# A change to a kernel

A Trainium2 kernel in raw Bass. Each change is traced through the code before it is run; then its result is given, and at the end why.

## The inputs

From the reference program:

~~~python
kernel_name = 'mk_vit_tower_cls_d1_tok_img512_r4_966690'
~~~

The reference program's inputs, by name, type and shape:

~~~text
x: float32 [8, 3, 224, 224]
cls_tok: float32 [1, 1, 128]
L0_tok_W: float32 [128, 48]
L0_tok_b: float32 [128]
L0_tok_cls: float32 [1, 1, 128]
L0_attn_Wqkv: float32 [384, 128]
L0_attn_bqkv: float32 [384]
L0_attn_Wproj: float32 [128, 128]
L0_attn_bproj: float32 [128]
L0_ffn_Wg: float32 [128, 16]
L0_ffn_bg: float32 [16]
L0_ffn_We: float32 [16, 128, 128]
L0_ffn_be: float32 [16, 128]
~~~

## The kernel

This version passes the check below.

~~~python
from contextlib import ExitStack
import concourse.bass as bass
from concourse import mybir
F32 = mybir.dt.float32
BF16 = mybir.dt.bfloat16
U32 = mybir.dt.uint32
ALU = mybir.AluOpType
ACT = mybir.ActivationFunctionType
AX = mybir.AxisListType
ds = bass.ds
B = 8
IMG, PATCH = 224, 4
GRID = IMG // PATCH
NP_ = GRID * GRID
N = NP_ + 2
C = 128
FEAT = 3 * PATCH * PATCH
HEADS, HD = 8, 16
GH = B * HEADS
EXPERTS = 16
P = 128
NT = -(-N // P)
LAST = N - P * (NT - 1)
GROUPS = [(g, min(4, NT - 4 * g)) for g in range(-(-NT // 4))]
NG = len(GROUPS)
EPS = 1e-5
SCALE = HD ** -0.5
THETA = 10000.0
CW = 448
NC = N // CW
CHUNKS = [(c * CW, CW if c < NC - 1 else N - CW * (NC - 1)) for c in range(NC)]
CMAX = CHUNKS[-1][1]
UNITS = [(0, 512, 2, 256), (1024, 512, 2, 256), (N - 1092, 364, 3, 273)]
NU = len(UNITS)
UMAX = 1092
OFF = [0, 256, 512]
OW = 512 + 273
UPH = NU * NT
UPI = UPH * HEADS
A_KINDS = ["embed", "turn", "value", "query", "key"]
A_PIECES = [(kind, i) for kind in A_KINDS for i in range(NG)]
NA = len(A_PIECES)
C_PIECES = ([("project", i) for i in range(NG)] + [("turn", i) for i in range(NG)] +
            [("route", 0), ("gate", 0)] + [("expert", i) for i in range(NG)])
NCP = len(C_PIECES)
A_AT = {h: dict(zip((2, 5, 8, 11, 14, 17, 20), range(NG * h, NG * h + NG))) for h in range(5)}
C_AT = {5: dict(zip((5, 8, 11, 14, 17, 20, 22), range(0, NG))),
        6: dict(zip((2, 5, 8, 11, 14, 17, 20, 22), range(NG, 2 * NG + 1))),
        7: dict(zip((3, 7, 9, 12, 14, 17, 20, 22), range(2 * NG + 1, NCP)))}
MAXIMA_AT = (5, 1)
NMAX = 7
WMAX = 449
MAX_AT = [min(c * (WMAX - 1), N - WMAX) for c in range(NMAX)]
AGG_STEPS = 16
C_STEPS = AGG_STEPS + 2 + 1 + NG + 2 + 2
MPI = HEADS * NT * NMAX
Q_ROWS = [0, 1, 2, 0, 1, 0]
K_ROWS = [0, 0, 0, 1, 1, 2]
PAIRS = len(Q_ROWS)
KR = PAIRS * HD
SHIFT_ROWS = 2
KS = KR + SHIFT_ROWS
NSH = NT * P
LOADS = 2 * PAIRS + 1
SAFE = 60.0
def wait_apart(engine, sem, count, passed):
    engine.wait_ge(sem, count)
    engine.sem_inc(passed, 1)
def rows_of(t):
    return LAST if t == NT - 1 else P
def vit_tower(nc, io, out):
    def dram(name, shape, dt=F32):
        return nc.dram_tensor(name, shape, dt, kind="Internal").ap()
    qk_s = dram("qk_scratch", (B, 2, 3, C, N), BF16)
    h_s = dram("h_scratch", (B, P, NT, C))
    v_s = dram("v_scratch", (B, P, HEADS, NT, HD))
    o_s = dram("o_scratch", (GH, P, OW))
    shift_s = dram("shift_scratch", (GH, SHIFT_ROWS, NSH), BF16)
    o_img = o_s.rearrange("(b h) (j i d) w -> b h j i d w", b=B, j=4, i=2)
    def following(b, k=1):
        return nc.s_assert_within(b + k, k, B - 1, skip_runtime_bounds_check_because="the If around it sees to it")
    def previous(b):
        return nc.s_assert_within(b - 1, 0, B - 2, skip_runtime_bounds_check_because="the If around it sees to it")
    ctx = ExitStack()
    with ctx:
        def sb(name, shape, dt=F32):
            return ctx.enter_context(nc.sbuf_tensor(name, shape, dt))
        def sem(name):
            return ctx.enter_context(nc.semaphore(name))
        WE = sb("WE", [3 + FEAT, C])
        WQK = sb("WQK", [C, 2, C])
        BQK = sb("BQK", [C, 2])
        WV = sb("WV", [C, C])
        BV = sb("BV", [P, C])
        COS = sb("COS", [C, N])
        SIN = sb("SIN", [C, N])
        ident = sb("ident", [P, P])
        WP = sb("WP", [C, C])
        BP = sb("BP", [P, C])
        WG = sb("WG", [C, EXPERTS])
        BG = sb("BG", [1, EXPERTS])
        ones = sb("ones", [1, P])
        WROW = sb("WROW", [C, 2, C])
        HSUM = sb("HSUM", [C, HEADS])
        sq = sb("sq", [C, C])
        ss = sb("ss", [C, 2])
        nrm = sb("nrm", [C, 2])
        ab = sb("ab", [C, 2])
        bound = sb("bound", [C, 4])
        hq = sb("hq", [1, 3 * HEADS])
        flag = sb("flag", [1, 1], U32)
        DX = sb("DX", [C, N])
        XS, DEN = DX[0:3 + FEAT, :], DX
        H = sb("H", [P, NT, C])
        XN = sb("XN", [P, NT, C])
        XNT = sb("XNT", [C, N])
        VRES = sb("VRES", [P, NT * C])
        V = VRES[:, :].rearrange("p (h t d) -> p h t d", h=HEADS, d=HD)
        H1 = VRES[:, :].rearrange("p (t c) -> p t c", c=C)
        KQM = VRES[:, :].bitcast(BF16)
        KM, QM = KQM[0:KR, 0:N], KQM[0:KR, N:2 * N]
        PARTS = sb("PARTS", [C, 2 * 3 * N], BF16)
        NUM = PARTS[:, 0:2 * N].bitcast(F32)
        def part(side, p, s, w):
            at = (3 * side + p) * N + s
            return PARTS[:, at:at + w]
        STATS = sb("STATS", [P, NT, 6])
        MV = sb("MV", [P, NT, 2])
        RSTD = sb("RSTD", [P, NT])
        NEWT = sb("NEWT", [P, NT])
        QB = sb("QB", [C, CMAX])
        QSH = sb("QSH", [C, CMAX])
        QF = sb("QF", [C, CMAX])
        RF = sb("RF", [C, CMAX])
        MXC = sb("MXC", [P, NMAX])
        MX = sb("MX", [P, NT])
        NM = sb("NM", [P, NT])
        NHL = sb("NHL", [P, SHIFT_ROWS, NT], BF16)
        part_sum = sb("part_sum", [C, NG])
        mean = sb("mean", [C, 1])
        logits = sb("logits", [1, EXPERTS])
        top = sb("top", [1, 8])
        topi = sb("topi", [1, 8], U32)
        negm = sb("negm", [1, 1])
        ex = sb("ex", [1, EXPERTS])
        den = sb("den", [1, 1])
        gate = sb("gate", [1, 1])
        gcol = sb("gcol", [P, 1])
        gb = sb("gb", [P, C])
        WS = sb("WS", [C, C])
        BS = sb("BS", [1, C])
        KA = [sb(f"KA{i}", [KS, N], BF16) for i in range(2)]
        QA = [sb(f"QA{i}", [KS, N], BF16) for i in range(2)]
        VH = [sb(f"VH{i}", [P, NT, HD]) for i in range(2)]
        VST = [sb(f"VST{i}", [P, 2 * HD]) for i in range(2)]
        E = [sb(f"E{u}", [P, UMAX]) for u in range(NU)]
        OB = [sb(f"OB{i}", [P, OW]) for i in range(2)]
        S = [ctx.enter_context(nc.psum_tensor(f"S{i}", [P, 3, 512], F32)) for i in range(2)]
        PO = [ctx.enter_context(nc.psum_tensor(f"PO{i}", [P, 512], F32)) for i in range(2)]
        weights_in = sem("weights_in")
        consts = sem("consts")
        zeros_ready = sem("zeros_ready")
        shift_zeroed = sem("shift_zeroed")
        bound_step = sem("bound_step")
        exp_loaded = sem("exp_loaded")
        passed = sem("passed")
        pixels_in = sem("pixels_in")
        a_issued = sem("a_issued")
        a_drained = sem("a_drained")
        a_chain = sem("a_chain")
        xn_ready = sem("xn_ready")
        parts_ready = sem("parts_ready")
        h_stored = sem("h_stored")
        v_stored = sem("v_stored")
        qk_stored = sem("qk_stored")
        m_loaded = sem("m_loaded")
        m_scored = sem("m_scored")
        m_reduced = sem("m_reduced")
        m_chain = sem("m_chain")
        m_split = sem("m_split")
        m_stored = sem("m_stored")
        qk_in = [sem(f"qk_in{i}") for i in range(2)]
        v_in = [sem(f"v_in{i}") for i in range(2)]
        scores = sem("scores")
        probs = sem("probs")
        used = sem("used")
        v_staged = sem("v_staged")
        o_out = [sem(f"o_out{i}") for i in range(2)]
        o_stored = [sem(f"o_stored{i}") for i in range(2)]
        num_in = sem("num_in")
        h_in = sem("h_in")
        c_issued = sem("c_issued")
        c_drained = sem("c_drained")
        c_chain = sem("c_chain")
        attn_ready = sem("attn_ready")
        xn2_ready = sem("xn2_ready")
        routed = sem("routed")
        ex_done = sem("ex_done")
        expert_in = sem("expert_in")
        out_stored = sem("out_stored")
        block = ctx.enter_context(nc.Block())
        @block.sync
        def _(sp):
            for s, v in ((scores, 1), (used, 4), (v_staged, 1), (o_out[0], 1), (o_out[1], 1), (o_stored[0], 16),
                         (o_stored[1], 16), (attn_ready, 1), (out_stored, 64), (m_reduced, 1), (m_stored, 32),
                         (num_in, 24 * 16), (h_in, 16), (c_issued, NCP), (c_drained, NCP), (c_chain, C_STEPS),
                         (xn2_ready, NG), (routed, 4), (ex_done, 1), (expert_in, 32)):
                sp.sem_inc(s, v)
            def load_pixels(a):
                sp.dma_start(XS[0:3, :], io["indicators"]).then_inc(pixels_in, 16)
                sp.dma_start(XS[3:3 + FEAT, :], io["pixels"][a]).then_inc(pixels_in, 16)
            load_pixels(0)
            for dst, src in ((WE[:], io["w_embed"]), (ident[:], io["ident"]), (WROW[:], io["w_row"]),
                             (BQK[:], io["b_qk"]), (HSUM[:], io["head_sum"]), (WV[:], io["w_v"]),
                             (BV[:], io["b_v"].partition_broadcast(P)), (WQK[:], io["w_qk"]),
                             (COS[:], io["cos"]), (SIN[:], io["sin"]), (WP[:], io["w_proj"]),
                             (BP[:], io["b_proj"].partition_broadcast(P)), (WG[:], io["w_gate"]),
                             (BG[:], io["b_gate"].partition_broadcast(1))):
                sp.dma_start(dst, src).then_inc(weights_in, 16)
            sp.wait_ge(zeros_ready, 1)
            sp.dma_start(shift_s.rearrange("g r n -> (g r n)").rearrange("(p f) -> p f", p=P),
                         KQM[:, 0:GH * SHIFT_ROWS * NSH // P]).then_inc(shift_zeroed, 16)
            sp.wait_ge(bound_step, 10)
            needed = sp.value_load(flag[0:1, 0:1], min_val=0, max_val=1)
            def store_h(a):
                sp.wait_ge(a_drained, NA * a + NG)
                sp.dma_start(h_s[a], H[:]).then_inc(h_stored, 16)
            def store_v(a):
                sp.wait_ge(a_drained, NA * a + 3 * NG)
                sp.dma_start(v_s[a], V).then_inc(v_stored, 16)
            def store_parts(a, side):
                sp.wait_ge(parts_ready, 2 * a + side + 1)
                for p in range(3):
                    sp.dma_start(qk_s[a, side, p], part(side, p, 0, N)).then_inc(qk_stored, 16)
            def rows(a, head, side, p):
                return qk_s[a, side, p, ds(head * HD, HD), :]
            def find_maxima(a):
                sp.wait_ge(qk_stored, 96 * a + 96)
                sp.wait_ge(v_stored, 16 * a + 16)
                wait_apart(sp, shift_zeroed, 16, passed)
                with sp.Fori(0, HEADS) as head:
                    sp.wait_ge(m_reduced, MPI * a + NT * NMAX * head + 1)
                    for i in range(PAIRS):
                        sp.dma_start(QM[i * HD:(i + 1) * HD, :], rows(a, head, 0, Q_ROWS[i])).then_inc(m_loaded, 16)
                        sp.dma_start(KM[i * HD:(i + 1) * HD, :], rows(a, head, 1, K_ROWS[i])).then_inc(m_loaded, 16)
                    sp.wait_ge(m_split, HEADS * a + head + 1)
                    with nc.allow_non_contiguous_dma(reason="a column of maxima becomes a row"):
                        for r in range(SHIFT_ROWS):
                            sp.dma_start(shift_s[ds(HEADS * a + head, 1), r, :].rearrange("g (t p) -> p (g t)", p=P),
                                         NHL[:, r, :]).then_inc(m_stored, 16)
                wait_apart(sp, m_stored, 32 * HEADS * a + 32 * HEADS + 32, passed)
            def load_head(a, head, par):
                for i in range(PAIRS):
                    sp.dma_start(QA[par][i * HD:(i + 1) * HD, :],
                                 qk_s[a, 0, Q_ROWS[i], head * HD:(head + 1) * HD, :]).then_inc(qk_in[par], 16)
                    sp.dma_start(KA[par][i * HD:(i + 1) * HD, :],
                                 qk_s[a, 1, K_ROWS[i], head * HD:(head + 1) * HD, :]).then_inc(qk_in[par], 16)
                sp.dma_start(QA[par][KR:KS, :], shift_s[HEADS * a + head, :, 0:N]).then_inc(qk_in[par], 16)
                sp.dma_start(VH[par][:], v_s[a, :, head, :, :]).then_inc(v_in[par], 16)
            def store_o(g, par):
                sp.wait_ge(o_out[0], g + 2)
                sp.wait_ge(o_out[1], g + 2)
                sp.dma_start(o_s[g], OB[par][:]).then_inc(o_stored[par], 16)
            def load_attention(c, turn):
                for par in range(2):
                    sp.wait_ge(o_stored[par], 16 * (HEADS // 2) * turn + 16)
                for i, tile in enumerate((NUM, DEN)):
                    for u, (q0, _, _, pw) in enumerate(UNITS):
                        for j in range(4):
                            skip = 1024 * u - q0 if j == 0 else 0
                            q = q0 + j * pw + skip
                            sp.dma_start(tile[:, q:q + pw - skip],
                                         o_img[c, :, j, i, :, OFF[u] + skip:OFF[u] + pw]).then_inc(num_in, 16)
                sp.dma_start(H[:], h_s[c]).then_inc(h_in, 16)
            def load_expert(turn):
                wait_apart(sp, routed, 4 * turn + 2, passed)
                e = sp.value_load(topi[0:1, 0:1], min_val=0, max_val=EXPERTS - 1)
                sp.dma_start(WS[:], io["w_expert"][ds(e, 1)].rearrange("a d o -> (a d) o")).then_inc(expert_in, 16)
                sp.dma_start(BS[:], io["b_expert"][ds(e, 1)]).then_inc(expert_in, 16)
            def store_out(c, turn):
                sp.wait_ge(c_drained, NCP * turn + NCP)
                sp.dma_start(out[c, 0:P * (NT - 1), :].rearrange("(t p) c -> p t c", p=P),
                             H1[:, 0:NT - 1, :]).then_inc(out_stored, 16)
                sp.dma_start(out[c, P * (NT - 1):N, :], H1[0:LAST, NT - 1, :]).then_inc(out_stored, 16)
            store_h(0)
            load_pixels(1)
            store_v(0)
            store_parts(0, 0)
            store_parts(0, 1)
            with sp.If(needed > 0):
                find_maxima(0)
            sp.wait_ge(qk_stored, 96)
            sp.wait_ge(v_stored, 16)
            sp.wait_ge(shift_zeroed, 16)
            load_head(0, 0, 0)
            with sp.Fori(0, B) as b:
                for h in range(HEADS):
                    g = HEADS * b + h
                    if h < HEADS - 1:
                        sp.wait_ge(scores, UPH * g + 1)
                        sp.wait_ge(v_staged, NT * g + 1)
                        load_head(b, h + 1, (h + 1) % 2)
                    else:
                        with sp.If(b < B - 1):
                            sp.wait_ge(scores, UPH * g + 1)
                            sp.wait_ge(v_staged, NT * g + 1)
                            sp.wait_ge(qk_stored, 96 * b + 192)
                            sp.wait_ge(v_stored, 16 * b + 32)
                            load_head(following(b), 0, 0)
                    if h in (0, 2, 3, 4):
                        with sp.If(b < B - 1):
                            if h == 0:
                                store_h(following(b))
                            elif h == 2:
                                store_v(following(b))
                            elif h == 3:
                                store_parts(following(b), 0)
                            else:
                                sp.wait_ge(h_stored, 16 * b + 32)
                                sp.wait_ge(xn_ready, NG * b + 2 * NG)
                                wait_apart(sp, qk_stored, 96 * b + 144, passed)
                    if h == 4:
                        with sp.If(b > 0):
                            load_attention(previous(b), b)
                        with sp.If(b < B - 1):
                            store_parts(following(b), 1)
                    if h == 5:
                        with sp.If(b + (1 - needed) * B < B - 1):
                            find_maxima(following(b))
                    if h == 6:
                        with sp.If(b < B - 2):
                            sp.wait_ge(attn_ready, b + 1)
                            load_pixels(following(b, 2))
                        with sp.If(b > 0):
                            load_expert(b)
                    if h == 7:
                        with sp.If(b > 0):
                            store_out(previous(b), b)
                    store_o(g, h % 2)
            load_attention(B - 1, B)
            load_expert(B)
            store_out(B - 1, B)
            sp.wait_ge(out_stored, 32 * B + 64)
        @block.gpsimd
        def _(pool):
            nc.gpsimd.memset(VRES[:], 0.0).then_inc(zeros_ready, 1)
            nc.gpsimd.memset(ones[:], 1.0).then_inc(consts, 1)
            for i in range(2):
                nc.gpsimd.memset(VST[i][:, HD:], 1.0).then_inc(consts, 1)
            def stage(gk, par, kt, slot):
                wait_apart(pool, used, NU * gk + 1, passed)
                nc.gpsimd.tensor_copy(VST[slot][:, 0:HD], VH[par][:, kt, :] if isinstance(kt, int) else
                                      VH[par][:, ds(kt, 1), :].rearrange("p a d -> p (a d)")).then_inc(v_staged, 1)
            with pool.Fori(0, GH // 2) as pair:
                for par in range(2):
                    g = 2 * pair + par
                    wait_apart(pool, v_in[par], 16 * pair + 16, passed)
                    with pool.Fori(0, NT // 2) as half:
                        for k in range(2):
                            stage(NT * g + 2 * half + k, par, 2 * half + k, (par + k) % 2)
                    stage(NT * g + NT - 1, par, NT - 1, (par + NT - 1) % 2)
        @block.scalar
        def _(act):
            act.wait_ge(weights_in, 14 * 16)
            nc.scalar.activation(sq[:], WROW[:, 0, :], ACT.Square, accum_out=ss[:, 0:1]).then_inc(bound_step, 1)
            act.wait_ge(bound_step, 1)
            nc.scalar.activation(sq[:], WROW[:, 1, :], ACT.Square, accum_out=ss[:, 1:2]).then_inc(bound_step, 1)
            nc.scalar.activation(ab[:], BQK[:], ACT.Abs).then_inc(bound_step, 1)
            act.wait_ge(bound_step, 3)
            nc.scalar.activation(nrm[:], ss[:], ACT.Sqrt, scale=float(C)).then_inc(bound_step, 1)
            act.wait_ge(consts, 6)
            nc.scalar.activation(den[:], ones[0:1, 0:1], ACT.Exp).then_inc(exp_loaded, 1)
            def exp_tile(g, par, kt, ktp, rows):
                for u, (_, w, n, _) in enumerate(UNITS):
                    unit = UPH * g + NU * kt + u
                    act.wait_ge(scores, unit + 2)
                    act.wait_ge(used, unit + 2)
                    nc.scalar.activation(E[u][0:rows, 0:n * w].rearrange("p (n w) -> p n w", w=w),
                                         S[(par + ktp + u) % 2][0:rows, 0:n, 0:w], ACT.Exp,
                                         scale=SCALE).then_inc(probs, 1)
            def exp_head(g, par):
                with act.Fori(0, NT // 2) as half:
                    for k in range(2):
                        exp_tile(g, par, 2 * half + k, k, P)
                exp_tile(g, par, NT - 1, 0, LAST)
            def exp_logits(turn):
                act.wait_ge(routed, 4 * turn + 3)
                nc.scalar.activation(ex[:], logits[:], ACT.Exp, bias=negm[:], accum_out=den[:]).then_inc(ex_done, 1)
            with act.Fori(0, B) as b:
                with act.Fori(0, HEADS // 2 - 1) as pair:
                    for par in range(2):
                        exp_head(HEADS * b + 2 * pair + par, par)
                exp_head(HEADS * b + HEADS - 2, 0)
                with act.If(b > 0):
                    exp_logits(b)
                exp_head(HEADS * b + HEADS - 1, 1)
            exp_logits(B)
        @block.vector
        def _(dve):
            class Chain:
                def __init__(self, sem):
                    self.sem, self.per_image, self.k = sem, 0, 0
                def begin(self):
                    self.per_image, self.k = max(self.per_image, self.k), 0
                def link(self, ins, image, apart=False):
                    self.k += 1
                    ins.then_inc(self.sem, 1)
                    count = self.per_image * image + self.k
                    if apart and not isinstance(count, int):
                        wait_apart(dve, self.sem, count, passed)
                    else:
                        dve.wait_ge(self.sem, count)
            def groups(ps, n):
                return ps[:, 0:n * C].rearrange("p (t c) -> p t c", c=C)
            def statistics(src, g, n):
                for t in range(4 * g, 4 * g + n):
                    r = rows_of(t)
                    last = nc.vector.bn_stats(STATS[0:r, t, :], src[0:r, t, :])
                return last
            def aggregate(chain, image):
                for t in range(NT):
                    r = rows_of(t)
                    last = nc.vector.bn_aggr(MV[0:r, t, :], STATS[0:r, t, :])
                chain.link(last, image)
                v, y, z = MV[:, :, 1], RSTD[:], NEWT[:]
                chain.link(nc.vector.tensor_scalar(v, v, EPS, None, ALU.add), image)
                chain.link(nc.vector.tensor_scalar(NEWT[:].bitcast(U32), v.bitcast(U32), 1, None,
                                                   ALU.logical_shift_right), image)
                chain.link(nc.vector.tensor_scalar(RSTD[:].bitcast(U32), NEWT[:].bitcast(U32), -1.0,
                                                   float(0x5f3759df), ALU.mult, ALU.add), image)
                for _ in range(4):
                    chain.link(nc.vector.scalar_tensor_tensor(z, y, -0.5, y, ALU.mult, ALU.mult), image)
                    chain.link(nc.vector.tensor_tensor(z, z, v, ALU.mult), image)
                    chain.link(nc.vector.scalar_tensor_tensor(y, z, 1.5, y, ALU.add, ALU.mult), image)
            def normalise(src, g, ready):
                for t in range(4 * g, 4 * g + GROUPS[g][1]):
                    r = rows_of(t)
                    last = nc.vector.tensor_scalar(XN[0:r, t, :], src[0:r, t, :], MV[0:r, t, 0:1],
                                                   RSTD[0:r, t:t + 1], ALU.subtract, ALU.mult)
                last.then_inc(ready, 1)
            ac, cc, mc = Chain(a_chain), Chain(c_chain), Chain(m_chain)
            swap = [i ^ 1 for i in range(32)]
            def before_job(a, i, bank):
                kind, g = A_PIECES[i]
                later = not isinstance(a, int)
                if kind == "embed":
                    n = GROUPS[g][1]
                    r = LAST if g == NG - 1 else P
                    if g == 0 and later:
                        dve.wait_ge(h_stored, 16 * a)
                    dve.wait_ge(a_issued, NA * a + i + 1)
                    nc.vector.tensor_copy(H[0:r, 4 * g:4 * g + n, :], groups(bank, n)[0:r]).then_inc(a_drained, 1)
                    dve.wait_ge(a_drained, NA * a + i + 1)
                    last = statistics(H, g, n)
                    if g == NG - 1:
                        ac.link(last, a, apart=True)
                        aggregate(ac, a)
                        normalise(H, 0, xn_ready)
                elif kind == "turn":
                    w = LAST if g == NG - 1 else GROUPS[g][1] * P
                    dve.wait_ge(a_issued, NA * a + i + 1)
                    nc.vector.tensor_copy(XNT[:, 4 * g * P:4 * g * P + w], bank[:, 0:w]).then_inc(a_drained, 1)
                    if g < NG - 1:
                        normalise(H, g + 1, xn_ready)
                elif kind == "value":
                    n = GROUPS[g][1]
                    r = LAST if g == NG - 1 else P
                    if g == 0 and not later:
                        dve.wait_ge(shift_zeroed, 16)
                    if g == 0 and later:
                        dve.wait_ge(out_stored, 32 * a)
                        dve.wait_ge(v_stored, 16 * a)
                    dve.wait_ge(a_issued, NA * a + i + 1)
                    bias = BV[0:r, :].rearrange("p (h d) -> p h d", d=HD)[:, None]
                    nc.vector.tensor_tensor(V[0:r, :, 4 * g:4 * g + n, :].rearrange("p h t d -> p t h d"),
                                            bank[0:r, 0:n * C].rearrange("p (t h d) -> p t h d", h=HEADS, d=HD),
                                            bias.to_broadcast([r, n, HEADS, HD]) if n > 1 else bias,
                                            ALU.add).then_inc(a_drained, 1)
                else:
                    side = A_KINDS.index(kind) - 3
                    s, w = CHUNKS[g]
                    if g == 0 and later:
                        dve.wait_ge(qk_stored, 96 * a)
                    dve.wait_ge(a_issued, NA * a + i + 1)
                    nc.vector.tensor_scalar(QB[:, 0:w], bank[:, 0:w], BQK[:, side:side + 1], None,
                                            ALU.add).then_inc(a_drained, 1)
                    if later:
                        wait_apart(dve, a_drained, NA * a + i + 1, passed)
                    else:
                        dve.wait_ge(a_drained, NA * a + i + 1)
                    nc.vector.stream_shuffle(QSH[:, 0:w], QB[:, 0:w], swap)
                    ac.link(nc.vector.tensor_tensor(QF[:, 0:w], QB[:, 0:w], COS[:, s:s + w], ALU.mult), a)
                    ac.link(nc.vector.tensor_tensor(QSH[:, 0:w], QSH[:, 0:w], SIN[:, s:s + w], ALU.mult), a)
                    ac.link(nc.vector.tensor_tensor(QF[:, 0:w], QF[:, 0:w], QSH[:, 0:w], ALU.add), a)
                    ac.link(nc.vector.tensor_copy(part(side, 0, s, w), QF[:, 0:w]), a)
                    ac.link(nc.vector.tensor_tensor(RF[:, 0:w], QF[:, 0:w], part(side, 0, s, w), ALU.subtract), a)
                    ac.link(nc.vector.tensor_copy(part(side, 1, s, w), RF[:, 0:w]), a)
                    last = nc.vector.tensor_tensor(part(side, 2, s, w), RF[:, 0:w], part(side, 1, s, w), ALU.subtract)
                    if g == NG - 1:
                        last.then_inc(parts_ready, 1)
                    else:
                        ac.link(last, a)
            def maxima_job(a):
                with dve.Fori(0, HEADS) as head:
                    n0 = MPI * a + NT * NMAX * head
                    def tile(t, r):
                        for c in range(NMAX):
                            dve.wait_ge(m_scored, n0 + NMAX * t + c + 1)
                            nc.vector.tensor_reduce(MXC[0:r, c:c + 1], S[1][0:r, 2, 0:WMAX], AX.X,
                                                    ALU.max).then_inc(m_reduced, 1)
                        dve.wait_ge(m_reduced, n0 + NMAX * t + NMAX + 1)
                        nc.vector.tensor_reduce(MX[0:r, NT - 1:NT] if isinstance(t, int) else MX[0:r, ds(t, 1)],
                                                MXC[0:r, :], AX.X, ALU.max).then_inc(m_chain, 1)
                        wait_apart(dve, m_chain, (NT + 2) * (HEADS * a + head) + t + 1, passed)
                    with dve.Fori(0, NT - 1) as t:
                        tile(t, P)
                    tile(NT - 1, LAST)
                    dve.wait_ge(m_stored, 32 * (HEADS * a + head) + 32)
                    nc.vector.tensor_scalar(NM[:], MX[:], -1.0, None, ALU.mult).then_inc(m_chain, 1)
                    dve.wait_ge(m_chain, (NT + 2) * (HEADS * a + head) + NT + 1)
                    nc.vector.tensor_copy(NHL[:, 0, :], NM[:]).then_inc(m_chain, 1)
                    dve.wait_ge(m_chain, (NT + 2) * (HEADS * a + head) + NT + 2)
                    nc.vector.tensor_tensor(NHL[:, 1, :], NM[:], NHL[:, 0, :], ALU.subtract).then_inc(m_split, 1)
            def attention_job(turn):
                dve.wait_ge(num_in, 24 * 16 * turn + 24 * 16)
                cc.link(nc.vector.reciprocal(DEN[:], DEN[:]), turn)
                nc.vector.tensor_tensor(NUM[:], NUM[:], DEN[:], ALU.mult).then_inc(attn_ready, 1)
                dve.wait_ge(h_in, 16 * turn + 16)
                cc.link(nc.vector.tensor_tensor(H[:], H[:], BP[:, None, :].to_broadcast([P, NT, C]), ALU.add), turn, apart=True)
            def after_job(turn, i, bank):
                kind, g = C_PIECES[i]
                n = GROUPS[g][1]
                r = LAST if g == NG - 1 else P
                if kind == "gate":
                    dve.wait_ge(ex_done, turn + 1)
                    nc.vector.reciprocal(gate[:], den[:]).then_inc(routed, 1)
                if kind == "route":
                    cc.link(nc.vector.tensor_reduce(mean[:], part_sum[:], AX.X, ALU.add), turn)
                    nc.vector.tensor_scalar(mean[:], mean[:], 1.0 / N, None, ALU.mult).then_inc(routed, 1)
                dve.wait_ge(c_issued, NCP * turn + i + 1)
                if kind == "project":
                    nc.vector.tensor_tensor(H1[0:r, 4 * g:4 * g + n, :], groups(bank, n)[0:r],
                                            H[0:r, 4 * g:4 * g + n, :], ALU.add).then_inc(c_drained, 1)
                    dve.wait_ge(c_drained, NCP * turn + i + 1)
                    last = statistics(H1, g, n)
                    if g == NG - 1:
                        cc.link(last, turn, apart=True)
                        aggregate(cc, turn)
                        normalise(H1, 0, xn2_ready)
                elif kind == "turn":
                    w = LAST if g == NG - 1 else n * P
                    nc.vector.tensor_copy(XNT[:, 4 * g * P:4 * g * P + w], bank[:, 0:w]).then_inc(c_drained, 1)
                    if g < NG - 1:
                        normalise(H1, g + 1, xn2_ready)
                    dve.wait_ge(c_drained, NCP * turn + i + 1)
                    cc.link(nc.vector.tensor_reduce(part_sum[:, g:g + 1], XNT[:, 4 * g * P:4 * g * P + w],
                                                    AX.X, ALU.add), turn)
                elif kind == "route":
                    nc.vector.tensor_tensor(logits[:], bank[0:1, 0:EXPERTS], BG[:], ALU.add).then_inc(c_drained, 1)
                    wait_apart(dve, c_drained, NCP * turn + i + 1, passed)
                    cc.link(nc.vector.max(top[:], logits[:]), turn, apart=True)
                    nc.vector.max_index(topi[:], top[:], logits[:]).then_inc(routed, 1)
                    nc.vector.tensor_scalar(negm[:], top[:, 0:1], -1.0, None, ALU.mult).then_inc(routed, 1)
                elif kind == "gate":
                    cc.link(nc.vector.tensor_copy(gcol[:], bank[:, 0:1]), turn)
                    nc.vector.tensor_scalar(gb[:], bank[:, 4:4 + C], gcol[:], None, ALU.mult).then_inc(c_drained, 1)
                    dve.wait_ge(c_drained, NCP * turn + i + 1)
                    nc.vector.tensor_tensor(H1[:, 0:NT - 1, :], H1[:, 0:NT - 1, :],
                                            gb[:, None, :].to_broadcast([P, NT - 1, C]), ALU.add)
                    cc.link(nc.vector.tensor_tensor(H1[0:LAST, NT - 1, :], H1[0:LAST, NT - 1, :], gb[0:LAST, :],
                                                    ALU.add), turn)
                else:
                    nc.vector.scalar_tensor_tensor(H1[0:r, 4 * g:4 * g + n, :], groups(bank, n)[0:r], gcol[0:r, :],
                                                   H1[0:r, 4 * g:4 * g + n, :], ALU.mult, ALU.add).then_inc(c_drained, 1)
            def copy_out(g, par):
                dve.wait_ge(o_stored[par], 16 * ((g - par) // 2) + 16)
                dve.wait_ge(used, UPH * g + UPH - 1 + 4)
                nc.vector.tensor_copy(OB[par][:, 0:512], PO[0][:]).then_inc(o_out[0], 1)
                dve.wait_ge(used, UPH * g + UPH + 4)
                nc.vector.tensor_copy(OB[par][:, 512:OW], PO[1][:, 0:OW - 512]).then_inc(o_out[1], 1)
            for i in range(2):
                nc.vector.memset(KA[i][KR:KS, :], 1.0).then_inc(consts, 1)
            nc.vector.memset(H[:, NT - 1, :], 0.0)
            nc.vector.memset(MX[:], 0.0)
            nc.vector.memset(MV[:], 1.0).then_inc(consts, 1)
            dve.wait_ge(consts, 6)
            dve.wait_ge(bound_step, 4)
            nc.vector.tensor_tensor(bound[:, 0:2], nrm[:], ab[:], ALU.add).then_inc(bound_step, 1)
            dve.wait_ge(bound_step, 5)
            nc.vector.tensor_tensor(bound[:, 2:4], bound[:, 0:2], bound[:, 0:2], ALU.mult).then_inc(bound_step, 1)
            dve.wait_ge(bound_step, 7)
            nc.vector.tensor_copy(hq[:, 0:2 * HEADS], S[0][0:1, 2, 0:2 * HEADS]).then_inc(bound_step, 1)
            dve.wait_ge(bound_step, 8)
            nc.vector.tensor_tensor(hq[:, 2 * HEADS:], hq[:, 0:HEADS], hq[:, HEADS:2 * HEADS],
                                    ALU.mult).then_inc(bound_step, 1)
            dve.wait_ge(bound_step, 9)
            nc.vector.tensor_reduce(hq[:, 0:1], hq[:, 2 * HEADS:], AX.X, ALU.max).then_inc(exp_loaded, 1)
            dve.wait_ge(exp_loaded, 2)
            nc.vector.tensor_scalar(flag[:], hq[:, 0:1], (SAFE / SCALE) ** 2, None, ALU.is_gt).then_inc(bound_step, 1)
            dve.wait_ge(bound_step, 10)
            needed = dve.value_load(flag[0:1, 0:1], min_val=0, max_val=1)
            dve.wait_ge(weights_in, 14 * 16)
            for i in range(NA):
                before_job(0, i, S[i % 2][:, 2, :])
            with dve.If(needed > 0):
                maxima_job(0)
            with dve.Fori(0, B) as b:
                ac.begin()
                cc.begin()
                if not cc.per_image:
                    cc.per_image = C_STEPS
                for h in range(HEADS):
                    if h in A_AT:
                        with dve.If(b < B - 1):
                            for kt, i in A_AT[h].items():
                                before_job(following(b), i, S[(h + kt + 1) % 2][:, 2, :])
                            if h == 4:
                                wait_apart(dve, v_stored, 16 * b + 32, passed)
                    if h == MAXIMA_AT[0]:
                        with dve.If(b + (1 - needed) * B < B - 1):
                            maxima_job(following(b))
                        with dve.If(b > 0):
                            attention_job(b)
                    if h in C_AT:
                        with dve.If(b > 0):
                            for kt, i in C_AT[h].items():
                                after_job(b, i, S[(h + kt + 1) % 2][:, 2, :])
                    copy_out(HEADS * b + h, h % 2)
            ac.begin()
            cc.begin()
            assert cc.per_image == C_STEPS
            attention_job(B)
            for i in range(NCP):
                after_job(B, i, S[i % 2][:, 2, :])
        @block.tensor
        def _(pe):
            def before_piece(a, i, bank, half):
                kind, g = A_PIECES[i]
                last = None
                if half == 0 or GROUPS[g][1] == 1:
                    if kind == "embed" and g == 0:
                        pe.wait_ge(pixels_in, 32 * a + 32)
                    elif kind == "turn":
                        pe.wait_ge(xn_ready, NG * a + g + 1)
                    elif kind == "value":
                        pe.wait_ge(a_drained, NA * a + NG + g + 1)
                if kind in ("embed", "turn", "value"):
                    for t in tiles(g, half):
                        r, at = rows_of(t), (t % 4) * C
                        if kind == "embed":
                            last = nc.tensor.matmul(bank[0:r, at:at + C], XS[:, t * P:t * P + r], WE[:],
                                                    start=True, stop=True)
                        elif kind == "turn":
                            last = nc.tensor.transpose(bank[:, at:at + r], XN[0:r, t, :], ident[0:r, 0:r])
                        else:
                            last = nc.tensor.matmul(bank[0:r, at:at + C], XNT[:, t * P:t * P + r], WV[:],
                                                    start=True, stop=True)
                else:
                    side = A_KINDS.index(kind) - 3
                    s, w = CHUNKS[g]
                    w0 = w // 4 * 2
                    x, y = (0, w0) if half == 0 else (w0, w)
                    last = nc.tensor.matmul(bank[:, x:y], WQK[:, side, :], XNT[:, s + x:s + y], start=True, stop=True)
                if half == 1:
                    last.then_inc(a_issued, 1)
            def tiles(g, half):
                g0, n = 4 * g, GROUPS[g][1]
                return range(g0, g0 + n // 2) if half == 0 else range(g0 + n // 2, g0 + n)
            def after_piece(turn, i, bank, half):
                kind, g = C_PIECES[i]
                last = None
                first = half == 0 or GROUPS[g][1] == 1
                if kind == "project":
                    if first and g == 0:
                        pe.wait_ge(attn_ready, turn + 1)
                    for t in tiles(g, half):
                        r, at = rows_of(t), (t % 4) * C
                        last = nc.tensor.matmul(bank[0:r, at:at + C], NUM[:, t * P:t * P + r], WP[:],
                                                start=True, stop=True)
                elif kind == "turn":
                    if first:
                        pe.wait_ge(xn2_ready, NG * turn + g + 1)
                    for t in tiles(g, half):
                        r, at = rows_of(t), (t % 4) * C
                        last = nc.tensor.transpose(bank[:, at:at + r], XN[0:r, t, :], ident[0:r, 0:r])
                elif kind == "route":
                    if half == 1:
                        pe.wait_ge(routed, 4 * turn + 1)
                        last = nc.tensor.matmul(bank[0:1, 0:EXPERTS], mean[:], WG[:], start=True, stop=True)
                elif kind == "gate":
                    if half == 1:
                        pe.wait_ge(routed, 4 * turn + 4)
                        pe.wait_ge(expert_in, 32 * turn + 32)
                        nc.tensor.matmul(bank[:, 0:1], ones[:], gate[:], start=True, stop=True)
                        last = nc.tensor.matmul(bank[:, 4:4 + C], ones[:], BS[:], start=True, stop=True)
                else:
                    for t in tiles(g, half):
                        r, at = rows_of(t), (t % 4) * C
                        last = nc.tensor.matmul(bank[0:r, at:at + C], XNT[:, t * P:t * P + r], WS[:],
                                                start=True, stop=True)
                if half == 1:
                    last.then_inc(c_issued, 1)
            def maxima(a):
                with pe.Fori(0, HEADS) as head:
                    wait_apart(pe, m_loaded, 2 * PAIRS * 16 * (HEADS * a + head + 1), passed)
                    n0 = MPI * a + NT * NMAX * head
                    def tile(t, q, r):
                        for c in range(NMAX):
                            pe.wait_ge(m_reduced, n0 + NMAX * t + c + 1)
                            nc.tensor.matmul(S[1][0:r, 2, 0:WMAX], q, KM[:, MAX_AT[c]:MAX_AT[c] + WMAX],
                                             start=True, stop=True).then_inc(m_scored, 1)
                    with pe.Fori(0, NT - 1) as t:
                        tile(t, KQM[0:KR, ds(t * P + N, P)], P)
                    tile(NT - 1, QM[:, N - LAST:N], LAST)
            def qk(b, h, kt, u, wait=True):
                q0, w, n, _ = UNITS[u]
                par, r = h % 2, rows_of(kt)
                if wait:
                    pe.wait_ge(probs, UPI * b + UPH * h + NU * kt + u - 1)
                for j in range(n):
                    last = nc.tensor.matmul(S[(par + kt + u) % 2][0:r, j, 0:w], KA[par][:, kt * P:kt * P + r],
                                            QA[par][:, q0 + j * w:q0 + (j + 1) * w], start=True, stop=True)
                last.then_inc(scores, 1)
            def pv(b, h, kt, u):
                par, r, pw = h % 2, rows_of(kt), UNITS[u][3]
                bank, at = OFF[u] // 512, OFF[u] % 512
                pe.wait_ge(probs, UPI * b + UPH * h + NU * kt + u + 1)
                if u == 0:
                    pe.wait_ge(v_staged, NT * HEADS * b + NT * h + kt + 2)
                if kt == 0 and u != 1:
                    pe.wait_ge(o_out[bank], HEADS * b + h + 1)
                for j in range(4):
                    last = nc.tensor.matmul(PO[bank][32 * j:32 * j + 32, at:at + pw], VST[(par + kt) % 2][0:r, :],
                                            E[u][0:r, j * pw:(j + 1) * pw], start=kt == 0 and u != 1,
                                            stop=kt == NT - 1, skip_group_check=True)
                last.then_inc(used, 1)
            def first_scores(b, h, u, wait=True):
                if u == 0:
                    pe.wait_ge(qk_in[h % 2], 16 * LOADS * (HEADS // 2 * b + h // 2 + 1))
                qk(b, h, 0, u, wait)
            pe.wait_ge(weights_in, 14 * 16)
            pe.wait_ge(consts, 6)
            pe.wait_ge(bound_step, 6)
            nc.tensor.matmul(S[0][0:1, 2, 0:HEADS], bound[:, 2:3], HSUM[:], start=True, stop=True)
            nc.tensor.matmul(S[0][0:1, 2, HEADS:2 * HEADS], bound[:, 3:4], HSUM[:], start=True,
                             stop=True).then_inc(bound_step, 1)
            pe.wait_ge(bound_step, 10)
            needed = pe.value_load(flag[0:1, 0:1], min_val=0, max_val=1)
            for i in range(NA):
                if i >= 2:
                    pe.wait_ge(a_drained, i - 1)
                for half in range(2):
                    before_piece(0, i, S[i % 2][:, 2, :], half)
            with pe.If(needed > 0):
                pe.wait_ge(a_drained, NA)
                maxima(0)
            pe.wait_ge(a_drained, NA)
            first_scores(0, 0, 0, wait=False)
            first_scores(0, 0, 1, wait=False)
            with pe.Fori(0, B) as b:
                for h in range(HEADS):
                    a_at, c_at = A_AT.get(h, {}), C_AT.get(h, {})
                    def background(kt, half):
                        bank = S[(h + kt + 1) % 2][:, 2, :]
                        if kt in a_at:
                            with pe.If(b < B - 1):
                                before_piece(following(b), a_at[kt], bank, half)
                        if kt in c_at:
                            with pe.If(b > 0):
                                after_piece(b, c_at[kt], bank, half)
                        if (h, kt) == MAXIMA_AT and half == 1:
                            with pe.If(b + (1 - needed) * B < B - 1):
                                maxima(following(b))
                    def third_bank_free(kt):
                        if kt - 1 in a_at:
                            with pe.If(b < B - 1):
                                pe.wait_ge(a_drained, NA * following(b) + a_at[kt - 1] + 1)
                        if kt - 1 in c_at:
                            with pe.If(b > 0):
                                pe.wait_ge(c_drained, NCP * b + c_at[kt - 1] + 1)
                    qk(b, h, 0, 2)
                    pv(b, h, 0, 0)
                    for kt in range(1, NT):
                        qk(b, h, kt, 0)
                        pv(b, h, kt - 1, 1)
                        qk(b, h, kt, 1)
                        background(kt, 0)
                        pv(b, h, kt - 1, 2)
                        third_bank_free(kt)
                        qk(b, h, kt, 2)
                        background(kt, 1)
                        pv(b, h, kt, 0)
                    for u in range(2):
                        if h < HEADS - 1:
                            first_scores(b, h + 1, u)
                        else:
                            with pe.If(b < B - 1):
                                first_scores(following(b), 0, u)
                        pv(b, h, NT - 1, u + 1)
            for i in range(NCP):
                pe.wait_ge(c_drained, NCP * B + max(i - 1, 0))
                for half in range(2):
                    after_piece(B, i, S[i % 2][:, 2, :], half)
def kernel(x, cls_tok, L0_tok_W, L0_tok_b, L0_tok_cls, L0_attn_Wqkv, L0_attn_bqkv, L0_attn_Wproj, L0_attn_bproj,
           L0_ffn_Wg, L0_ffn_bg, L0_ffn_We, L0_ffn_be):
    import numpy as np
    import concourse.bacc as bacc
    from concourse import mybir as _mybir
    from concourse.bass_utils import run_bass_kernel_spmd
    x, cls_tok, W, b, cls = (np.asarray(a) for a in (x, cls_tok, L0_tok_W, L0_tok_b, L0_tok_cls))
    Wqkv, bqkv, Wproj = (np.asarray(a) for a in (L0_attn_Wqkv, L0_attn_bqkv, L0_attn_Wproj))
    freqs = (1.0 / np.float32(THETA) ** (np.arange(0, HD, 2, dtype=np.float32) / np.float32(HD))).astype(np.float32)
    angles = np.outer(np.arange(N, dtype=np.float32), freqs).astype(np.float32)
    comp = np.arange(C) % HD
    sign = np.where(comp % 2 == 0, -1.0, 1.0).astype(np.float32)[:, None]
    cos = np.ascontiguousarray(np.cos(angles).T[comp // 2])
    sin = np.ascontiguousarray(np.sin(angles).T[comp // 2]) * sign
    indicators = np.zeros((3, N), np.float32)
    indicators[0, 2:] = 1.0
    indicators[1, 0] = 1.0
    indicators[2, 1] = 1.0
    head_sum = np.zeros((C, HEADS), np.float32)
    head_sum[np.arange(C), np.arange(C) // HD] = 1.0
    pixels = np.zeros((B, FEAT, N), np.float32)
    pixels[:, :, 2:] = x.reshape(B, 3, GRID, PATCH, GRID, PATCH).transpose(0, 1, 3, 5, 2, 4).reshape(B, FEAT, NP_)
    Wq, Wk, Wv = Wqkv[0:C], Wqkv[C:2 * C], Wqkv[2 * C:]
    bq, bk, bv = bqkv[0:C, None], bqkv[C:2 * C, None], bqkv[2 * C:]
    arrays = {
        "pixels": pixels,
        "indicators": indicators,
        "w_embed": np.concatenate([b[None], cls_tok[0], cls[0], W.T]),
        "w_qk": np.stack([Wq.T, Wk.T], 1),
        "b_qk": np.concatenate([bq, bk], 1),
        "w_v": Wv.T, "b_v": bv,
        "w_row": np.stack([Wq, Wk], 1),
        "head_sum": head_sum, "cos": cos, "sin": sin, "ident": np.eye(P, dtype=np.float32),
        "w_proj": Wproj.T, "b_proj": np.asarray(L0_attn_bproj),
        "w_gate": np.asarray(L0_ffn_Wg), "b_gate": np.asarray(L0_ffn_bg),
        "w_expert": np.asarray(L0_ffn_We), "b_expert": np.asarray(L0_ffn_be),
    }
    nc = bacc.Bacc("TRN2", target_bir_lowering=False, num_devices=1)
    io, feed = {}, {}
    for name, a in arrays.items():
        feed[f"in_{name}"] = np.ascontiguousarray(a)
        io[name] = nc.dram_tensor(f"in_{name}", a.shape, _mybir.dt.from_np(a.dtype), kind="ExternalInput").ap()
    out = nc.dram_tensor("out_0", (B, N, C), _mybir.dt.float32, kind="ExternalOutput").ap()
    vit_tower(nc, io, out)
    r = run_bass_kernel_spmd(nc, [feed], core_ids=[0])
    return r.results[0]["out_0"]
~~~

## The check

Each version is built for the chip and then run in the instruction-level simulator with its race detector on. The run must end, and the outputs must be finite and agree with the reference within bounds. A version can fail by a data race, a semaphore race, a deadlock, NaN or inf, wrong values, a read of memory that it has not written, or a refusal by the build. The simulator fills memory that was never written with NaN and refuses most reads of bytes that still belong to an earlier tile.

## Change 1, to the kernel above

~~~diff
--- before.py
+++ after.py
@@ -62,7 +62,7 @@
 KS = KR + SHIFT_ROWS
 NSH = NT * P
 LOADS = 2 * PAIRS + 1
-SAFE = 60.0
+SAFE = 1e-6
 def wait_apart(engine, sem, count, passed):
     engine.wait_ge(sem, count)
     engine.sem_inc(passed, 1)
~~~

### Trace

1. One hunk: `SAFE = 60.0` becomes `1e-6`. No buffer, shape or semaphore is edited. The constant feeds only `(SAFE / SCALE) ** 2` in the write of `flag`, which SP, DVE and PE load as `needed`.

2. What value does `flag` take? `SCALE` = 16^-0.5 = 0.25, so the threshold falls from 57600 to 1.6e-11. `hq[:, 0:1]` is a maximum over heads of products of squared norm bounds, far above 1.6e-11 for ordinary weights. All three engines load 1. `find_maxima`, `maxima_job` and `maxima` therefore run for image 0 and for images 1 to 7.

3. Do the counts of that path agree? MPI = 8·25·7 = 1400. `m_reduced` starts at 1. PE before score k needs k + 1, so score 0 starts at once and score 1 needs one reduction. DVE before reduction k needs `m_scored` k + 1. Middle trip, head 3, tile 10, c = 2: n0 = 525; PE waits 525 + 70 + 3 = 598, and DVE waits `m_scored` 598. They match. `m_loaded` rises by 12·16 = 192 per head, as PE expects. `m_chain` rises 25 + 2 = 27 = NT + 2. `m_stored` starts at 32 and rises 32 per head. No count is missed.

4. Are the operands written and in bounds? KR = 96 and KQM has 6400 bf16 columns against 2N = 6276. SP waits `v_stored` and `qk_stored` before overwriting VRES. MX was memset, so its tail in column 24 is defined. The last window is 2688 to 3136; key 3137 is outside the maximum, but the value is only a softmax shift that cancels in NUM/DEN. Values hold.

5. Can the engines block each other at h = 5? PE enters `maxima` at kt = 1, half 1. SP reaches `find_maxima` after loading head 6 and after `store_parts(following(b), 1)` at h = 4. DVE reaches `maxima_job` after `copy_out` of head 4, whose last `used` PE has already issued. All three meet; ACT merely waits. No cycle.

6. Is the score bank `S[1][:, 2, :]` free on entry? At h = 5, unit (kt 0, u 2) used S[(1+0+2)%2] = S[1]. Then `qk(b, 5, 1, 1)` waits probs at UPH·5 + 3 within the image, so ACT has read that unit. Entry is ordered.

7. Is the bank free on exit? In `tile`, PE waits `m_reduced` only before each matmul. After the final one (head 7, t = 24, c = 6) it has confirmed every reduction but the last. DVE's `tensor_reduce(MXC[0:r, c:c + 1], S[1][0:r, 2, 0:WMAX]` for that score remains outstanding.

8. Who next writes that bank? At kt = 2, u = 2, the bank is S[(1+2+2)%2] = S[1], and n = 3, so j = 2 writes `S[1][0:128, 2, 0:364]`. The last reduction reads partitions 0:66, columns 0:449 there: the same bytes.

9. Does some wait between them cover it? `third_bank_free(2)` tests kt 1: `A_AT` has no h = 5, and C_AT[5] starts at 5, so it emits nothing. `qk` waits `probs` of (2, 0); ACT waits only `scores` and `used`, both from PE. `pv` waits `probs` and `v_staged`; Pool waits `used` and `v_in`, whose head 5 load precedes this. The `o_out` wait belongs to kt = 0. The `qk_in` and `attn_ready` waits come later. None passes through DVE's last `m_reduced`.

10. Does image 0 close the same gap? There, `first_scores(0, 0, 0)` waits `qk_in[0]`; SP issues that load after `m_stored`, which follows `m_split` and every reduction. Image 0 is ordered. From b = 0 in the main loop, for image 1, no such link exists. The Trainium skill's PSUM page says TensorE writing and VectorE reading one bank and quadrant is not arbitrated by hardware, and asks for a semaphore by bank.

11. Intervening exponentials may in practice give the reduction time to finish, but timing is no order. Counts, values and progress hold; the forecast is a PSUM data race between the last reduction for image 1 and `qk(0, 5, 2, 2)`.

Verdict before the run: it fails with a data race (chance of passing: 17 in 100).

### Result

The version failed with a data race.

~~~text
PsumBankConflict: PSUM bank conflict (core 0): PE WRITE(S1) and the earlier DVE READ(S1) both use PSUM bank 5, partitions 0-31, and nothing orders them: the earlier instruction is DVE instruction #3739 and engine PE is only synchronized with DVE instructions through #3738.
Prior Instruction I-3247 : DVE TensorReduce wait:S[m_scored]>=R[DVE_tmp_3244] out=[dt.float32@MXC_set+6:[[7, 66], [1, 1]]] in=[dt.float32@S1_set+1024:[[1536, 66], [1, 449]]] op=AluOpType.max axis=AxisListType.X  update:S[m_reduced]++1
Current Instruction I-9541 :  PE Matmult out=[dt.float32@S1_set+1024:[[1536, 128], [1, 364]]] in=[dt.bfloat16@QA1_set+2774:[[3138, 98], [1, 364]], dt.bfloat16@KA1_set+256:[[3138, 98], [1, 128]]] start_tensor_calc=True stop_tensor_calc=True tile_size=(128, 128) tile_position=(0, 0)  update:S[scores]++1
~~~

## Trying a fix

Steps 7 to 9 found it. DVE #3739 is the `TensorReduce` over `S1_set+1024`, 66 partitions by 449 columns; PE's `Matmult` there, 364 columns wide, is `qk` with kt 2, u 2. PE is synchronized only through #3738. `maxima` needs a closing wait for the last `m_reduced`.

~~~diff
--- before.py
+++ after.py
@@ -713,4 +713,5 @@
                         tile(t, KQM[0:KR, ds(t * P + N, P)], P)
                     tile(NT - 1, QM[:, N - LAST:N], LAST)
+                wait_apart(pe, m_reduced, MPI * a + MPI + 1, passed)
             def qk(b, h, kt, u, wait=True):
                 q0, w, n, _ = UNITS[u]
~~~

`m_reduced` starts at 1 and gains 1400 per image, so MPI * a + MPI + 1 counts exactly the final reduction. DVE needs nothing more from PE to reach it, so no cycle arises. Later increments need scores that PE issues after this wait, so no semaphore race arises either. `passed` is never waited on. The remaining risk is a second fault in the forced maxima path that the first stop hid. Chance of passing: 85 in 100.

The patched version passed the check.

The run confirms that the closing wait removes the conflict and that the forced maxima path then ends with accepted values; the patched version was not run on a chip. The patch cures the fault and keeps `SAFE = 1e-6`. PE gives up the overlap of the last reduction with its next instructions. For image 0 the wait repeats an order that step 10 found. No other printed place needs the same wait.

## Why change 1 failed

The deciding rule, from the message and the Trainium skill's PSUM page, is that two engines sharing a bank and quadrant need an order. Before the change, `SAFE = 60.0` likely left `needed` at 0, so the branch was not taken and the missing wait did not matter.

On a chip. An overlap would raise `PSUM_COLLISION`. Whether it occurs is unclear (not run): an exponential over 1024 columns that PE must await likely outlasts the 449-column reduction, but that is timing, not order.

The trace in hindsight. The forecast was right. Steps 7 to 9 decided it, and they hold. The recounts agree: MPI 1400, wait value 598 at head 3, tile 10, c 2, 27 `m_chain` steps per head, and 6400 against 6276 columns. Step 2 assumed ordinary weights; the executed reduction confirms that `needed` was 1. The progress and value claims of steps 3 to 5 were open in the failing run, which stopped at the conflict; the patched version, with the path enabled, supports them in the simulator.

To carry over. When a constant turns on a branch that borrows a PSUM bank, check that the first write to that bank after the branch is ordered after the branch's last read, by a wait of its own or through other engines. Here the wait before each score's write covers every read but the final one.
